# A change to a kernel

A Trainium2 kernel in Tile. Each change is traced through the code before it is run; then its result is given, and at the end why.

## The inputs

From the reference program:

~~~python
kernel_name = 'mk_xattn_ffn_d2_seqx_r4_8e1316'
~~~

The reference program's inputs, by name, type and shape:

~~~text
x: float32 [16, 112, 256]
ctx_1024: float32 [16, 375, 256]
mask_1x1xSxS2_ff0: float32 [1, 1, 112, 375]
mask_BxS_bk1: bool [16, 112]
L0_xattn_wq: float32 [256, 256]
L0_xattn_wk: float32 [256, 256]
L0_xattn_wv: float32 [256, 256]
L0_xattn_wo: float32 [256, 256]
L0_ffn_wr: float32 [8, 256]
L0_ffn_w1: float32 [8, 256, 1024]
L0_ffn_b1: float32 [8, 1024]
L0_ffn_w2: float32 [8, 1024, 256]
L0_ffn_b2: float32 [8, 256]
L1_ffn_gate_w: float32 [256, 8]
L1_ffn_w1: float32 [8, 256, 1024]
L1_ffn_w2: float32 [8, 1024, 256]
L1_ffn_w3: float32 [8, 256, 1024]
~~~

## The kernel

This version passes the check below. Parts that the changes do not touch are left out, as marked.

~~~python
from contextlib import ExitStack
import concourse.bass as bass
import concourse.tile as tile
from concourse import mybir
from concourse.masks import make_identity
from concourse._compat import with_exitstack
F32 = mybir.dt.float32
I32 = mybir.dt.int32
U32 = mybir.dt.uint32
U8 = mybir.dt.uint8
AF = mybir.ActivationFunctionType
ALU = mybir.AluOpType
AX = mybir.AxisListType
PSUM = bass.MemoryType.PSUM
DRAM = bass.MemoryType.DRAM
B, S, S2, D = 16, 112, 375, 256
H, HD = 16, 16
E, F = 8, 1024
KC = D // 128
FC = F // 128
NK, KT = 3, 125
T = B * S
TOP_K = 2
CAP = max(8, int(max(1, T * TOP_K // E) * 1.25))
NJ = CAP // S
ROWS = E * CAP
FULL = T
# ... lines 28 to 34 stand in the diff
JITTER2 = 0.02
assert CAP == NJ * S and S2 == NK * KT and CAP1 == 5 * ST and (FULL - CAP1) % (3 * ST) == 0
@with_exitstack
def xattn_ffn_kernel(ctx: ExitStack, tc: tile.TileContext, a: dict, out: bass.AP):
    nc = tc.nc
    const = ctx.enter_context(tc.tile_pool(name="const", bufs=1))
    dram = ctx.enter_context(tc.tile_pool(name="dram", bufs=1, space=DRAM))
    wpool = ctx.enter_context(tc.tile_pool(name="wpool", bufs=2))
    small = ctx.enter_context(tc.tile_pool(name="small", bufs=2))
    ident = const.tile([128, 128], F32, name="ident")
    make_identity(nc, ident)
    ones = const.tile([S, S], F32, name="ones")
    nc.gpsimd.memset(ones, 1.0)
    before = const.tile([S, S], F32, name="before")
    nc.gpsimd.affine_select(
        out=before, in_=ones, pattern=[[1, S]], compare_op=ALU.is_gt, fill=0.0, base=0, channel_multiplier=-1
    )
    iota8 = const.tile([S, E], F32, name="iota8")
# ... lines 53 to 66 stand in the diff
    bias1 = const.tile([S, B], F32, name="bias1")
    wrT = const.tile([128, KC, E], F32, name="wrT")
    gw = const.tile([128, KC, E], F32, name="gw")
    b1T = const.tile([128, E, FC], F32, name="b1T")
    mults = const.tile([S, B, TOP_K], F32, name="mults")
    dest1 = const.tile([S, B, TOP_K], I32, name="dest1")
    macc1 = const.tile([S, B + 1, E], F32, name="macc1")
    nc.gpsimd.memset(macc1[:, 0, :], 0.0)
    most = const.tile([1, 1], I32, name="most")
    def w_in(src, e, name, pool=wpool):
        t = pool.tile([128, KC, F], F32, tag="w", name=f"{name}_{e}")
        nc.sync.dma_start(out=t, in_=src[e].rearrange("(k p) f -> p k f", p=128))
        return t
    def w_out(src, e, name, pool=wpool):
# ... lines 81 to 86 stand in the diff
        nc.vector.bn_aggr(out=mv[:, j, :], in_=st)
    def rstd_of(mv, n):
        v = small.tile([S, n], F32, tag=f"var{n}", name="var")
        nc.vector.tensor_scalar(v, mv[:, :, 1], EPS, None, ALU.add)
        r = small.tile([S, n], F32, tag=f"rstd{n}", name="rstd")
        nc.vector.tensor_scalar(r.bitcast(I32), v.bitcast(I32), 1, None, ALU.arith_shift_right)
        nc.vector.tensor_scalar(r.bitcast(I32), r.bitcast(I32), -1.0, float(0x5F3759DF), ALU.mult, ALU.add)
        t = small.tile([S, n], F32, tag=f"newton{n}", name="newton")
        for _ in range(3):
            nc.gpsimd.tensor_tensor(t, r, r, ALU.mult)
            nc.gpsimd.tensor_tensor(t, t, v, ALU.mult)
            nc.gpsimd.tensor_scalar(t, t, -0.5, 1.5, ALU.mult, ALU.add)
# ... lines 99 to 106 stand in the diff
        for k in range(KC):
# ... lines 108 to 121 stand in the diff
            iota8.unsqueeze(1).unsqueeze(1).to_broadcast(full),
            num.unsqueeze(3).to_broadcast(full),
            ALU.is_equal,
# ... lines 125 to 131 stand in the diff
        return m
    def places(psum, tag, acc, t0, oh, m, n):
# ... lines 134 to 142 stand in the diff
    def scatter(name, slots, rows, src):
        inst = nc.gpsimd.indirect_dma_start(
            out=slots[:, :], out_offset=bass.IndirectOffsetOnAxis(ap=rows, axis=0), in_=src, in_offset=None
        ).ins
        if scattered[name]:
            tc.declare_no_dep(inst, group=name, reason="other rows")
# ... lines 149 to 159 stand in the diff
    c_T = [cpool.tile([128, KC, S2], F32, name=f"cT_{b}") for b in range(B)]
    with tc.tile_pool(name="aw", bufs=1) as aw, tc.tile_pool(name="ap", bufs=2) as ap, tc.tile_pool(
        name="ps_sc", bufs=4, space=PSUM
    ) as ps_sc, tc.tile_pool(name="ps_t", bufs=3, space=PSUM) as ps_t, tc.tile_pool(
        name="ps_av", bufs=1, space=PSUM
    ) as ps_av:
        wq = aw.tile([128, KC, D], F32, name="wq")
        wk = aw.tile([128, KC, D], F32, name="wk")
        wv = aw.tile([128, KC, D], F32, name="wv")
        wo = aw.tile([128, KC, D], F32, name="wo")
# ... lines 170 to 176 stand in the diff
            nc.sync.dma_start(out=c_nat[b], in_=a["ctx_1024"][b].rearrange("(c p) d -> p c d", p=KT))
        def load_x(b0, n):
            nc.sync.dma_start(out=x[:, b0 : b0 + n, :], in_=a["x"][b0 : b0 + n].rearrange("b s d -> s b d"))
        def load_w(q, t, n):
            q.dma_start(out=t, in_=a[f"L0_xattn_{n}"].rearrange("(k p) f -> p k f", p=128))
        load_c(0)
        load_w(nc.scalar, wk, "wk")
        load_x(0, 2)
        load_w(nc.scalar, wq, "wq")
        load_w(nc.sync, wv, "wv")
        nc.sync.dma_start(out=nmask, in_=a["mask_1x1xSxS2_ff0"][0, 0])
# ... lines 188 to 197 left out
        load_c(3)
        nc.sync.dma_start(out=wr_nat, in_=a["L0_ffn_wr"])
        nc.sync.dma_start(out=gw, in_=a["L1_ffn_gate_w"].rearrange("(k p) e -> p k e", p=128))
        nc.sync.dma_start(out=b1_nat, in_=a["L0_ffn_b1"].rearrange("e (k p) -> (e k) p", p=128))
        load_c(4)
        nc.sync.dma_start(out=mrow, in_=a["mask_BxS_bk1"])
        load_c(5)
        load_x(8, 4)
        for b in range(6, B):
            load_c(b)
# ... lines 208 to 223 stand in the diff
        band = ap.tile([128, 2, 4, HD], F32, tag="raw", name="band", bufs=1)
        nc.vector.tensor_copy(band, ident.rearrange("q (i p d) -> q p i d", i=4, p=2))
# ... lines 226 to 232 stand in the diff
            return ps_t.tile([128, 512], F32, tag="t", name=name)
        def context_T(b):
            for k in range(KC):
                ps = bank("ps_c")
                for c in range(NK):
                    nc.tensor.transpose(
                        ps[:, c * KT : (c + 1) * KT], c_nat[b][:, c, k * 128 : (k + 1) * 128], ident[:KT, :KT]
                    )
                if k:
                    nc.vector.tensor_copy(c_T[b][:, k, :], ps[:, :S2])
                else:
                    nc.scalar.copy(c_T[b][:, k, :], ps[:, :S2])
        def key_T(b, c):
            if c == 0:
                kTs[b] = ap.tile([128, KC, S2], F32, tag="kT", name="kT")
            ps = bank("ps_k")
            for k in range(KC):
                nc.tensor.matmul(
                    ps[:, :S2], wk[:, k, c * 128 : (c + 1) * 128], c_T[b][:, k, :], start=(k == 0), stop=(k == KC - 1)
                )
            nc.scalar.copy(kTs[b][:, c, :], ps[:, :S2])
# ... lines 254 to 268 left out
        def layer_norm1(g):
            mv = small.tile([S, QB, 2], F32, tag="mv1", name="mv1")
# ... lines 271 to 273 left out
        def normed1(g):
            mv, rstd = xn1[g]
# ... lines 276 to 285 left out
        def query_T(g):
            xnT = qTs[g]
            qT = qTs[g] = ap.tile([128, 2, KC, QB * S], F32, tag="qT", name="qT")
# ... lines 289 to 297 left out
            nc.vector.tensor_scalar(qT[:, 1], src, par[:, 1:2], None, ALU.mult)
        def queries_first(b):
            raw = raws.pop(b)
            ps = bank("ps_r")
            for n in range(NG):
                nc.tensor.transpose(ps[:S, n * 128 : (n + 1) * 128], raw[:, n, :], ident)
            src = ps[:S, :].rearrange("s (n i w) -> s n i w", n=NG, i=4)
            rs = small.tile([S, NG, 4, 1], F32, tag="rs", name="rs")
            nc.vector.reciprocal(rs, src[:, :, :, HD : HD + 1])
            o = ap.tile([S, NG, 4, HD], F32, tag="o", name="o", bufs=1)
            nc.vector.tensor_tensor(o, src[:, :, :, 0:HD], rs.to_broadcast([S, NG, 4, HD]), ALU.mult)
            raws[b] = o
        def heads_first(b):
            o = raws.pop(b).rearrange("s n i d -> s (n i d)")
            oTs[b] = ap.tile([128, KC, S], F32, tag="oT", name="oT", bufs=1)
            ps = bank("ps_u")
            for k in range(KC):
                nc.tensor.transpose(ps[:, k * S : (k + 1) * S], o[:, k * 128 : (k + 1) * 128], ident[:S, :S])
            nc.scalar.copy(oTs[b], ps[:, : KC * S].rearrange("p (k s) -> p k s", k=KC))
        def output(b):
            oT = oTs.pop(b)
            ps = bank("ps_o")
# ... lines 320 to 325 stand in the diff
        def normed2(b):
            mv, rstd = xn2[b]
            xn2[b] = normed(ap, mv, rstd, 0, x[:, b, :], "xn2", 6)
        def routing_T(b):
            xTs[b] = ap.tile([128, KC, S], F32, tag="xT", name="xT", bufs=1)
            ps = bank("ps_xT")
            for k in range(KC):
                nc.tensor.transpose(ps[:, k * S : (k + 1) * S], xn2[b][:, k * 128 : (k + 1) * 128], ident[:S, :S])
            nc.scalar.copy(xTs[b], ps[:, : KC * S].rearrange("p (k s) -> p k s", k=KC))
        def logits(b):
# ... lines 336 to 342 stand in the diff
                nc.tensor.matmul(ps[:S, :E], xT[:, k, :], wrT[:, k, :], start=(k == 0), stop=(k == KC - 1))
            nc.vector.tensor_copy(lgs[g][:, b - t0, :], ps[:S, :E])
# ... lines 345 to 371 stand in the diff
            qT, kT = qTs[b // QB], kTs[b]
            q0 = (b % QB) * S
            ps = []
            for i in range(4):
                r = slice(32 * i, 32 * i + 32)
                t = ps_sc.tile([S, S2], F32, tag="sc", name="ps_s")
                nc.tensor.matmul(t, qT[r, p, c, q0 : q0 + S], kT[r, c, :], start=True, stop=True)
                ps.append(t)
            return ps, small.tile([S, 4], F32, tag="nmx", name="nmx"), []
        def least(got, i):
            ps, nmx, ss = got
            s = ap.tile([S, S2], F32, tag="s", name="s", bufs=8)
            nc.vector.tensor_tensor_reduce(
                out=s, in0=ps[i], in1=nmask, scale=1.0, scalar=BIG, op0=ALU.add, op1=ALU.min,
                accum_out=nmx[:, i : i + 1],
            )
            ss.append(s)
        def exps(got, i):
            nc.scalar.activation(got[2][i], got[2][i], AF.Exp, bias=got[1][:, i : i + 1], scale=-1.0)
        def turn(k, got, c):
            pt = bank("ps_at")
            for i, s in enumerate(got[2]):
                nc.tensor.transpose(pt[:KT, i * S : (i + 1) * S], s[:, c * KT : (c + 1) * KT], ident[:S, :S])
            aT = ap.tile([KT, 4, S], F32, tag="aT", name="aT", bufs=4)
            src = pt[:KT, : 4 * S].rearrange("k (i s) -> k i s", i=4)
            if c == 1:
                nc.vector.tensor_copy(aT, src)
            else:
                nc.scalar.copy(aT, src)
            turned[k, c] = aT
        def weigh(k, c):
            b, n = divmod(k, NG)
            aT = turned.pop((k, c))
            if b not in avs:
                avs[b] = ps_av.tile([128, NG, S], F32, tag="av", name="av")
            for i in range(4):
                h = 8 * (n // 2) + 2 * i + n % 2
                nc.tensor.matmul(
                    avs[b][32 * i : 32 * i + 32, n, :],
                    vs[b % 2][:, c, h, :],
                    aT[:, i, :],
                    start=(c == 0),
                    stop=(c == NK - 1),
                )
            if n == NG - 1 and c == NK - 1:
                raws[b] = ap.tile([128, NG, S], F32, tag="raw", name="raw", bufs=1)
                nc.scalar.copy(raws[b], avs.pop(b))
        def small_T():
            mrow_f = ap.tile([B, S], F32, tag="raw", name="mrow_f", bufs=1)
# ... lines 421 to 427 stand in the diff
            nc.vector.tensor_copy(wrT, psr[:, : KC * E].rearrange("p (k e) -> p k e", e=E))
            psb = bank("psb")
            nc.tensor.transpose(psb[:, : E * FC], b1_nat, ident[: E * FC, : E * FC])
            nc.vector.tensor_copy(b1T, psb[:, : E * FC].rearrange("p (e k) -> p e k", k=FC))
        STEPS = NG * B
        beside = {}
        def put(step, place, f, *args):
            beside.setdefault((step, place), []).append((f, args))
        for b in range(B):
            if b:
                at = NG * (b - 1)
                put(at, 0, context_T, b)
                put(at + 1, 0, key_T, b, 0)
                put(at + 1, 2, value, b, 2, 1)
                put(at + 2, 0, key_T, b, 1)
                if b % QB == 0:
                    put(at - 3, 2, layer_norm1, b // QB)
                    put(at - 1, 0, normed1, b // QB)
                    put(at, 2, query_n, b // QB)
                    put(at + 3, 0, query_T, b // QB)
                put(at + 3, 1, value, b, 0, 2)
            at = NG * b
# ... lines 450 to 455 left out
        for g, (t0, n) in enumerate(GROUPS):
            at = NG * (t0 + n - 1) + 12
# ... lines 458 to 460 left out
        engines = {mybir.EngineType.PE, mybir.EngineType.Activation, mybir.EngineType.DVE}
        with tc.manual_schedule(engines=engines):
# ... lines 463 to 473 left out
            for step in range(max(at for at, _ in beside) + 1):
# ... lines 475 to 487 left out
                if now:
                    exps(got, 1)
                    least(got, 2)
                    least(got, 3)
                back = 2 <= step < STEPS + 2
                if back:
                    weigh(step - 2, 0)
                    weigh(step - 2, 1)
                if was:
                    turn(step - 1, was, 1)
                if now:
                    exps(got, 2)
                place(1)
                if now:
                    exps(got, 3)
                if back:
                    weigh(step - 2, 2)
                if was:
                    turn(step - 1, was, 2)
                place(2)
    HALVES = ((0, 3), (3, 2))
    with tc.tile_pool(name="fp", bufs=2) as fp, tc.tile_pool(name="fw", bufs=2) as fw, tc.tile_pool(name="ps_ft", bufs=2, space=PSUM) as ps_ft, tc.tile_pool(
# ... lines 510 to 516 stand in the diff
            after_scatters("xg", load)
# ... lines 518 to 523 stand in the diff
            for f in range(FC):
                ps = ps_fh.tile([128, 3 * S], F32, tag="h", name="ps_h")
                for k in range(KC):
                    nc.tensor.matmul(
                        ps[:, : nj * S],
                        w1[:, k, f * 128 : (f + 1) * 128],
                        xsT[:, k, j0 * S : (j0 + nj) * S],
                        start=(k == 0),
                        stop=(k == KC - 1),
                    )
                nc.scalar.activation(
# ... lines 535 to 551 stand in the diff
            (xs, b2), w1, w2 = nxt, w1_next, w2_next
            if e + 1 < E:
                nxt = load_slots(e + 1)
# ... lines 555 to 673 stand in the diff
    ) as vpool, tc.tile_pool(name="gw", bufs=2) as gwp, tc.tile_pool(name="ps_gh", bufs=2, space=PSUM) as ps_gh, tc.tile_pool(
        name="ps_gy", bufs=2, space=PSUM
    ) as ps_gy, tc.tile_pool(name="ps_gt", bufs=2, space=PSUM) as ps_gt:
        MAXT = 3
        def slots1(e, r0, nt):
            xs = gp.tile([ST, CAP1 // ST, D], F32, tag="xs", name="xs")
            row = e * FULL + r0
            load = nc.sync.dma_start(
                out=xs[:, :nt, :], in_=xg1[row : row + nt * ST, :].rearrange("(j p) d -> p j d", p=ST)
            )
            after_scatters("xg1", load)
            xT = gp.tile([128, KC, CAP1], F32, tag="xT", name="xT")
            for j in range(nt):
                ps = ps_gt.tile([128, KC, ST], F32, tag="t", name="ps_t")
                for k in range(KC):
                    nc.tensor.transpose(ps[:, k, :], xs[:, j, k * 128 : (k + 1) * 128], ident)
                nc.vector.tensor_copy(xT[:, :, j * ST : (j + 1) * ST], ps)
            return xT
        def hidden1(w1, w3, xT, j0, nt):
            n = nt * ST
            hT = gp.tile([128, FC, MAXT * ST], F32, tag="hT", name="hT")
            for f in range(FC):
# ... lines 696 to 726 left out
        pending = None
        xT = slots1(0, 0, CAP1 // ST)
        for e in range(E):
            w1, w3, w2 = weights1(e)
            xT_next = None
            for j0, nt in ((0, 3), (3, 2)):
                hT = hidden1(w1, w3, xT, j0, nt)
# ... lines 734 to 737 left out
                pending = (hT, w2, e * FULL + j0 * ST, nt)
            xT = xT_next
        result1(*pending)
        n_most = nc.values_load(most[0:1, 0:1], min_val=0, max_val=T)
        with tc.If(n_most > CAP1):
            for e in range(E):
                w1, w3, w2 = weights1(e)
                for r0 in range(CAP1, FULL, MAXT * ST):
                    hT = hidden1(w1, w3, slots1(e, r0, MAXT), 0, MAXT)
                    result1(hT, w2, e * FULL + r0, MAXT)
        for t in range(B):
            for k in range(TOP_K):
                yt = gp.tile([S, D], F32, tag="yt", name="yt", bufs=8)
                nc.gpsimd.indirect_dma_start(
                    out=yt,
                    out_offset=None,
                    in_=yg1[:, :],
                    in_offset=bass.IndirectOffsetOnAxis(ap=dest1[:, t, k : k + 1], axis=0),
# ... lines 756 to 781 left out
~~~

## The check

Each version is built for the chip and then run in the instruction-level simulator with its race detector on. The run must end, and the outputs must be finite and agree with the reference within bounds. A version can fail by a data race, a semaphore race, a deadlock, NaN or inf, wrong values, a read of memory that it has not written, or a refusal by the build. The simulator fills memory that was never written with NaN and refuses most reads of bytes that still belong to an earlier tile. Tile gives a tile its slot at its first write; tiles of one tag take their slots in the order in which the code first writes them, while other ready work may be reordered; a deadlock over slots is found when the kernel is built. The race detector takes semaphore waits and drains, with what follows from them, as order. Queue order serves between TensorE's matmuls and transposes, except in the row-tile case below; on another engine it does not order a compute instruction's write after an earlier compute instruction's read, whatever the distance. It also counts as data races, when nothing orders them, two engines on one PSUM bank and 32-partition quadrant, reads included; two matmuls from different row tiles of one tiling mode into one bank and quadrant; and two Pool instructions in which different Q7 cores both read or both write the same 16 partitions, the cores being counted from each operand's start partition. A wait on an engine's compute instruction covers its earlier compute instructions. Most reads of SBUF or PSUM bytes last written under another tensor's name are refused, padding included.

## Change 1, to the kernel above

~~~diff
--- before.py
+++ after.py
@@ -28,7 +28,8 @@
 CAP1 = 640
 ST = 128
 NG = 4
-G = 4
+GROUPS = ((0, 4), (4, 4), (8, 4), (12, 2), (14, 1), (15, 1))
+W = D + 4
 EPS = 1e-5
 NEG_BIG = 1.0e9
 BIG = 3.0e38
@@ -53,14 +54,18 @@
     nc.gpsimd.iota(iota8, pattern=[[1, E]], base=0, channel_multiplier=0, allow_small_or_imprecise_dtypes=True)
     spare = const.tile([S, 1], F32, name="spare")
     nc.gpsimd.iota(spare, pattern=[[0, 1]], base=ROWS, channel_multiplier=1, allow_small_or_imprecise_dtypes=True)
-    zeros = const.tile([128, D], F32, name="zeros")
-    nc.gpsimd.memset(zeros, 0.0)
-    xg = dram.tile([ROWS + S, D], F32, name="xg")
-    yg = dram.tile([ROWS + S, D], F32, name="yg")
+    blank = const.tile([128, W], F32, name="blank")
+    nc.gpsimd.memset(blank, 0.0)
+    nc.gpsimd.iota(
+        blank[:, W - 1 : W], pattern=[[0, 1]], base=T, channel_multiplier=1, allow_small_or_imprecise_dtypes=True
+    )
+    numbers = const.tile([S, B], F32, name="numbers")
+    nc.gpsimd.iota(numbers, pattern=[[S, B]], base=0, channel_multiplier=1, allow_small_or_imprecise_dtypes=True)
+    xg = dram.tile([ROWS + S, W], F32, name="xg")
+    xd = dram.tile([T + 128, D], F32, name="xd")
     xg1 = dram.tile([E * FULL, D], F32, name="xg1")
     yg1 = dram.tile([E * FULL, D], F32, name="yg1")
     x = const.tile([S, B, D], F32, name="x")
-    gates = const.tile([S, B, TOP_K], F32, name="gates")
     dest = const.tile([S, B, TOP_K], I32, name="dest")
     macc = const.tile([S, B + 1, E], F32, name="macc")
     nc.gpsimd.memset(macc[:, 0, :], 0.0)
@@ -81,6 +86,8 @@
         t = pool.tile([128, FC, D], F32, tag="w", name=f"{name}_{e}")
         nc.sync.dma_start(out=t, in_=src[e].rearrange("(k p) d -> p k d", p=128))
         return t
+    def of_group(n, shape, name, dtype=F32):
+        return small.tile([S, 4, *shape], dtype, tag=name, name=name, bufs=3)[:, :n]
     def stats(mv, j, xt):
         st = small.tile([S, 6], F32, tag="st", name="st")
         nc.vector.bn_stats(out=st, in_=xt)
@@ -99,8 +106,8 @@
             nc.gpsimd.tensor_tensor(r, r, t, ALU.mult)
         return r
     def normed(pool, mv, rstd, j, xt, tag, bufs=2):
-        xn = pool.tile([S, D], F32, tag=tag, name=tag, bufs=bufs)
-        nc.vector.tensor_scalar(xn, xt, mv[:, j, 0:1], rstd[:, j : j + 1], ALU.subtract, ALU.mult)
+        xn = pool.tile([S, W], F32, tag=tag, name=tag, bufs=bufs)
+        nc.vector.tensor_scalar(xn[:, :D], xt, mv[:, j, 0:1], rstd[:, j : j + 1], ALU.subtract, ALU.mult)
         return xn
     def transposed(psum, tag, dst, src):
         ps = psum.tile([128, KC, S], F32, tag=tag, name="ps_t")
@@ -108,14 +115,14 @@
             nc.tensor.transpose(ps[:, k, :], src[:, k * 128 : (k + 1) * 128], ident[:S, :S])
         nc.scalar.copy(dst, ps)
     def top2(lg, n):
-        srt = small.tile([S, n, 8], F32, tag=f"srt{n}", name="srt")
-        ind = small.tile([S, n, 8], U32, tag=f"ind{n}", name="ind")
+        srt = of_group(n, [8], "srt")
+        ind = of_group(n, [8], "ind", U32)
         for j in range(n):
             nc.vector.max(srt[:, j, :], lg[:, j, :])
             nc.vector.max_index(ind[:, j, :], srt[:, j, :], lg[:, j, :])
-        num = small.tile([S, n, TOP_K], F32, tag=f"num{n}", name="num")
+        num = of_group(n, [TOP_K], "num")
         nc.vector.tensor_copy(num, ind[:, :, 0:TOP_K])
-        oh = small.tile([S, n, TOP_K, E], F32, tag=f"oh{n}", name="oh")
+        oh = of_group(n, [TOP_K, E], "oh")
         full = [S, n, TOP_K, E]
         nc.vector.tensor_tensor(
             oh,
@@ -125,7 +132,7 @@
         )
         return srt, num, oh
     def choices(acc, t0, oh, n):
-        m = small.tile([S, n, E], F32, tag=f"m{n}", name="m")
+        m = of_group(n, [E], "m")
         nc.vector.tensor_tensor(m, oh[:, :, 0, :], oh[:, :, 1, :], ALU.add)
         for j in range(n):
             nc.vector.tensor_tensor(acc[:, t0 + j + 1, :], acc[:, t0 + j, :], m[:, j, :], ALU.add)
@@ -134,9 +141,9 @@
         psp = psum.tile([S, n, E], F32, tag=tag, name="ps_p")
         nc.tensor.matmul(psp, before, m, start=True, stop=False)
         nc.tensor.matmul(psp, ones, acc[:, t0 : t0 + n, :], start=False, stop=True)
-        pr = small.tile([S, n, TOP_K, E], F32, tag=f"pr{n}", name="pr")
+        pr = of_group(n, [TOP_K, E], "pr")
         nc.vector.tensor_tensor(pr, oh, psp.unsqueeze(2).to_broadcast([S, n, TOP_K, E]), ALU.mult)
-        pos = small.tile([S, n, TOP_K], F32, tag=f"pos{n}", name="pos")
+        pos = of_group(n, [TOP_K], "pos")
         nc.vector.tensor_reduce(pos, pr, AX.X, ALU.add)
         return pos
     scattered = {"xg": [], "xg1": []}
@@ -149,11 +156,24 @@
         tc.add_to_no_dep_group(name, inst)
         scattered[name].append(inst)
     def after_scatters(name, load):
-        for inst in scattered[name]:
+        wait_for(load.ins, scattered[name])
+    def wait_for(inst, others):
+        for other in others:
             tc.add_manual_dep(
-                load.ins, inst.name,
-                mybir.DependencyInfo(mybir.DependencyClass.Sync, mybir.DependencyReason.DATA), reason="slots",
+                inst, other.name,
+                mybir.DependencyInfo(mybir.DependencyClass.Sync, mybir.DependencyReason.DATA), reason="order",
             )
+    def add_to_tokens(name, e, total, token, y, added):
+        inst = nc.gpsimd.indirect_dma_start(
+            out=total[:, :], out_offset=bass.IndirectOffsetOnAxis(ap=token, axis=0), in_=y, in_offset=None,
+            compute_op=ALU.add,
+        ).ins
+        group = f"{name}{e}"
+        if added[-1]:
+            tc.declare_no_dep(inst, group=group, reason="other rows")
+        tc.add_to_no_dep_group(group, inst)
+        wait_for(inst, added[-2])
+        added[-1].append(inst)
     cstack = ExitStack()
     cpool = cstack.enter_context(tc.tile_pool(name="cpool", bufs=1))
     c_nat = [cpool.tile([KT, NK, D], F32, name=f"c_{b}") for b in range(B)]
@@ -170,7 +190,7 @@
         nmask = aw.tile([S, S2], F32, name="nmask")
         mrow = aw.tile([B, S], U8, name="mrow")
         wr_nat = ap.tile([E, D], F32, tag="xn2", name="wr_nat", bufs=6)
-        b1_nat = aw.tile([E * FC, 128], F32, name="b1_nat")
+        b1_nat = ap.tile([E * FC, 128], F32, tag="xT", name="b1_nat", bufs=1)
         vs = [aw.tile([KT, NK, H, 2 * HD], F32, name=f"v_{i}") for i in range(2)]
         par = aw.tile([128, 2], F32, name="par")
         def load_c(b):
@@ -208,16 +228,16 @@
             if b == 9:
                 load_x(12, 4)
         nc.sync.dma_start(
-            out=xg[0:ROWS, :].rearrange("(p r) d -> p r d", p=128),
-            in_=zeros.unsqueeze(1).to_broadcast([128, ROWS // 128, D]),
+            out=xg[0:ROWS, :].rearrange("(r p) d -> p r d", p=128),
+            in_=blank.unsqueeze(1).to_broadcast([128, ROWS // 128, W]),
         )
-        nc.sync.dma_start(out=yg[ROWS : ROWS + S, :], in_=zeros[:S, :])
+        based = [nc.sync.dma_start(out=xd[T : T + 128, :], in_=blank[:, :D]).ins]
         w1_next, w2_next = w_in(a["L0_ffn_w1"], 0, "w1"), w_out(a["L0_ffn_w2"], 0, "w2")
         for slots in (xg1, yg1):
             for e in range(E):
                 nc.sync.dma_start(
                     out=slots[e * FULL : (e + 1) * FULL, :].rearrange("(p r) d -> p r d", p=128),
-                    in_=zeros.unsqueeze(1).to_broadcast([128, FULL // 128, D]),
+                    in_=blank[:, :D].unsqueeze(1).to_broadcast([128, FULL // 128, D]),
                 )
         for v in vs:
             nc.gpsimd.memset(v, 1.0)
@@ -226,7 +246,6 @@
         nc.vector.tensor_reduce(par, band.rearrange("q p i d -> q p (i d)"), AX.X, ALU.add)
         nc.vector.tensor_scalar(par, par, -1.0 / HD**0.5, None, ALU.mult)
         QB = 2
-        GROUPS = ((0, 4), (4, 4), (8, 4), (12, 2), (14, 1), (15, 1))
         group_of = {b: g for g, (t0, n) in enumerate(GROUPS) for b in range(t0, t0 + n)}
         qTs, kTs, avs, raws, oTs, xTs, xn1, xn2, lgs, routed, turned = ({} for _ in range(11))
         def bank(name):
@@ -320,6 +339,7 @@
             for k in range(KC):
                 nc.tensor.matmul(ps[:S, :D], oT[:, k, :], wo[:, k, :], start=(k == 0), stop=(k == KC - 1))
             nc.vector.tensor_tensor(x[:, b, :], ps[:S, :D], x[:, b, :], ALU.add)
+            based.append(nc.sync.dma_start(out=xd[b * S : (b + 1) * S, :], in_=x[:, b, :]).ins)
             mv = small.tile([S, 1, 2], F32, tag="mv2", name="mv2")
             stats(mv, 0, x[:, b, :])
             xn2[b] = mv, rstd_of(mv, 1)
@@ -336,7 +356,7 @@
             g = group_of[b]
             t0, n = GROUPS[g]
             if b == t0:
-                lgs[g] = small.tile([S, n, E], F32, tag=f"lg{n}", name="lg")
+                lgs[g] = of_group(n, [E], "lg")
             xT = xTs.pop(b)
             ps = bank("ps_l")
             for k in range(KC):
@@ -345,27 +365,34 @@
         def route_a(g):
             t0, n = GROUPS[g]
             srt, num, oh = top2(lgs.pop(g), n)
-            routed[g] = srt, num, oh, choices(macc, t0, oh, n)
+            e2 = of_group(n, [], "e2")
+            nc.vector.tensor_tensor(e2, srt[:, :, 1], srt[:, :, 0], ALU.subtract)
+            nc.scalar.activation(e2, e2, AF.Exp)
+            m = choices(macc, t0, oh, n)
+            info = of_group(n, [W - D], "info")
+            den = of_group(n, [], "den")
+            nc.vector.tensor_scalar(den, e2, 1.0, None, ALU.add)
+            nc.vector.reciprocal(den, den)
+            nc.vector.tensor_tensor(info[:, :, 0], e2, den, ALU.mult)
+            nc.vector.tensor_tensor(info[:, :, 1], den, info[:, :, 0], ALU.subtract)
+            nc.vector.tensor_copy(info[:, :, 2], num[:, :, 0])
+            nc.vector.tensor_copy(info[:, :, 3], numbers[:, t0 : t0 + n])
+            for j in range(n):
+                nc.scalar.copy(xn2[t0 + j][:, D:W], info[:, j, :])
+            routed[g] = num, oh, m
         def route_b(g):
             t0, n = GROUPS[g]
-            srt, num, oh, m = routed.pop(g)
+            num, oh, m = routed.pop(g)
             pos = places(ps_t, "t", macc, t0, oh, m, n)
-            keep = small.tile([S, n, TOP_K], F32, tag=f"keep{n}", name="keep")
+            keep = of_group(n, [TOP_K], "keep")
             nc.vector.tensor_scalar(keep, pos, float(CAP), None, ALU.is_lt)
-            row = small.tile([S, n, TOP_K], F32, tag=f"row{n}", name="row")
+            row = of_group(n, [TOP_K], "row")
             nc.vector.scalar_tensor_tensor(row, num, float(CAP), pos, ALU.mult, ALU.add)
             nc.vector.scalar_tensor_tensor(row, row, spare, keep, ALU.subtract, ALU.mult)
             nc.vector.tensor_scalar(dest[:, t0 : t0 + n, :], row, spare, None, ALU.add)
             for j in range(n):
                 for k in range(TOP_K):
                     scatter("xg", xg, dest[:, t0 + j, k : k + 1], xn2[t0 + j])
-            e2 = small.tile([S, n], F32, tag=f"e2{n}", name="e2")
-            nc.vector.tensor_tensor(e2, srt[:, :, 1], srt[:, :, 0], ALU.subtract)
-            nc.scalar.activation(e2, e2, AF.Exp)
-            den = small.tile([S, n], F32, tag=f"den{n}", name="den")
-            nc.vector.tensor_scalar(den, e2, 1.0, None, ALU.add)
-            nc.vector.reciprocal(gates[:, t0 : t0 + n, 0], den)
-            nc.vector.tensor_tensor(gates[:, t0 : t0 + n, 1], e2, gates[:, t0 : t0 + n, 0], ALU.mult)
         def scores(k):
             b, n = divmod(k, NG)
             c, p = n // 2, n % 2
@@ -421,7 +448,7 @@
             nc.vector.tensor_copy(mrow_f, mrow)
             psm = bank("psm")
             nc.tensor.transpose(psm[:S, :B], mrow_f, ident[:B, :B])
-            nc.vector.tensor_scalar(bias1, psm[:S, :B], NEG_BIG, -NEG_BIG, ALU.mult, ALU.add)
+            nc.vector.tensor_scalar(bias1, psm[:S, :B], -NEG_BIG, NEG_BIG, ALU.mult, ALU.add)
             psr = bank("psr")
             for k in range(KC):
                 nc.tensor.transpose(psr[:, k * E : (k + 1) * E], wr_nat[:, k * 128 : (k + 1) * 128], ident[:E, :E])
@@ -510,7 +537,7 @@
         name="ps_fh", bufs=3, space=PSUM
     ) as ps_fh, tc.tile_pool(name="ps_fy", bufs=2, space=PSUM) as ps_fy:
         def load_slots(e):
-            t = fp.tile([S, NJ, D], F32, tag="xs", name="xs")
+            t = fp.tile([S, NJ, W], F32, tag="xs", name="xs")
             load = nc.sync.dma_start(
                 out=t, in_=xg[e * CAP : (e + 1) * CAP, :].rearrange("(j p) d -> p j d", p=S)
             )
@@ -518,6 +545,13 @@
             b2 = fp.tile([S, D], F32, tag="b2", name="b2")
             nc.sync.dma_start(out=b2, in_=a["L0_ffn_b2"][e : e + 1, :].to_broadcast([S, D]))
             return t, b2
+        def weights_of(xs, e):
+            gate = fp.tile([S, NJ], F32, tag="gate", name="gate", bufs=3)
+            nc.vector.scalar_tensor_tensor(gate, xs[:, :, D + 2], float(e), xs[:, :, D + 1], ALU.is_equal, ALU.mult)
+            nc.vector.tensor_tensor(gate, gate, xs[:, :, D], ALU.add)
+            token = fp.tile([S, NJ], I32, tag="token", name="token", bufs=3)
+            nc.vector.tensor_copy(token, xs[:, :, D + 3])
+            return gate, token
         def hidden0(xsT, w1, e, half):
             j0, nj = HALVES[half]
             hT = fp.tile([128, FC, 3 * S], F32, tag="hT", name="hT")
@@ -535,17 +569,21 @@
                     hT[:, f, : nj * S], ps[:, : nj * S], AF.Gelu_apprx_tanh, bias=b1T[:, e, f : f + 1]
                 )
             return hT
-        def result0(hT, w2, b2, y, half):
+        added = [based]
+        def result0(e, hT, w2, b2, half, gate, token):
             j0, nj = HALVES[half]
+            if half == 0:
+                added.append([])
             for j in range(nj):
                 ps = ps_fy.tile([S, D], F32, tag="y", name="ps_y")
                 for f in range(FC):
                     nc.tensor.matmul(
                         ps, hT[:, f, j * S : (j + 1) * S], w2[:, f, :], start=(f == 0), stop=(f == FC - 1)
                     )
-                nc.vector.tensor_tensor(y[:, j0 + j, :], ps, b2, ALU.add)
-        def store0(e, y):
-            nc.sync.dma_start(out=yg[e * CAP : (e + 1) * CAP, :].rearrange("(j p) d -> p j d", p=S), in_=y)
+                y = fp.tile([S, D], F32, tag="y", name="y", bufs=4)
+                nc.vector.tensor_tensor(y, ps, b2, ALU.add)
+                nc.vector.tensor_scalar(y, y, gate[:, j0 + j : j0 + j + 1], None, ALU.mult)
+                add_to_tokens("xd", e, xd, token[:, j0 + j : j0 + j + 1], y, added)
         nxt = load_slots(0)
         pending = None
         for e in range(E):
@@ -555,119 +593,187 @@
                 pool = wpool if e % 2 else fw
                 w1_next = w_in(a["L0_ffn_w1"], e + 1, "w1", pool)
                 w2_next = w_out(a["L0_ffn_w2"], e + 1, "w2", pool)
+            gate, token = weights_of(xs, e)
             xsT = fp.tile([128, KC, CAP], F32, tag="xsT", name="xsT")
             for j in range(NJ):
                 ps = ps_ft.tile([128, KC, S], F32, tag="t", name="ps_t")
                 for k in range(KC):
                     nc.tensor.transpose(ps[:, k, :], xs[:, j, k * 128 : (k + 1) * 128], ident[:S, :S])
                 nc.vector.tensor_copy(xsT[:, :, j * S : (j + 1) * S], ps)
-            y = fp.tile([S, NJ, D], F32, tag="y", name="y")
             for half in range(2):
                 hT = hidden0(xsT, w1, e, half)
                 if pending is not None:
-                    result0(*pending[0])
-                    if pending[1] is not None:
-                        store0(*pending[1])
-                pending = ((hT, w2, b2, y, half), (e, y) if half else None)
-        result0(*pending[0])
-        store0(*pending[1])
+                    result0(*pending)
+                pending = (e, hT, w2, b2, half, gate, token)
+        result0(*pending)
     with tc.tile_pool(name="bp", bufs=2) as bp, tc.tile_pool(name="ps_bs", bufs=2, space=PSUM) as ps_bs, tc.tile_pool(
         name="ps_bt", bufs=3, space=PSUM
     ) as ps_bt, tc.tile_pool(name="ps_bo", bufs=2, space=PSUM) as ps_bo, tc.tile_pool(
         name="ps_bl", bufs=1, space=PSUM
     ) as ps_bl:
-        def combine(t):
-            for k in range(TOP_K):
-                yt = bp.tile([S, D], F32, tag="yt", name="yt", bufs=6)
-                nc.gpsimd.indirect_dma_start(
-                    out=yt,
-                    out_offset=None,
-                    in_=yg[:, :],
-                    in_offset=bass.IndirectOffsetOnAxis(ap=dest[:, t, k : k + 1], axis=0),
-                )
-                nc.vector.scalar_tensor_tensor(
-                    x[:, t, :], yt, gates[:, t, k : k + 1], x[:, t, :], ALU.mult, ALU.add
-                )
-        def route1(g):
-            rstd = rstd_of(mv4s[g], G)
-            psl = ps_bl.tile([S, G, E], F32, tag="l", name="ps_l")
-            xns = []
-            for j in range(G):
-                b = g * G + j
-                xn = normed(bp, mv4s[g], rstd, j, x[:, b, :], "xn2", 6)
-                xns.append(xn)
-                xT = bp.tile([128, KC, S], F32, tag="xT", name="xT")
-                transposed(ps_bt, "t", xT, xn)
-                for k in range(KC):
-                    nc.tensor.matmul(
-                        psl[:, j, :], xT[:, k, :], gw[:, k, :], start=(k == 0), stop=(k == KC - 1)
-                    )
-            lg = small.tile([S, G, E], F32, tag="lg", name="lg")
-            nc.vector.tensor_copy(lg, psl)
-            srt, num, oh = top2(lg, G)
-            full = [S, G, TOP_K, E]
+        LOADS = ((0, 1), (1, 3), (4, 4), (8, 4), (12, 4))
+        for t0, n in LOADS:
+            load = nc.sync.dma_start(
+                out=x[:, t0 : t0 + n, :], in_=xd[t0 * S : (t0 + n) * S, :].rearrange("(b s) d -> s b d", s=S)
+            )
+            wait_for(load.ins, added[-1])
+        norm3, xn3, qTs, ss, aTs, pos_ = {}, {}, {}, {}, {}, {}
+        mv4s, norm4, xn4, xT4, lgs, routed = {}, {}, {}, {}, {}, {}
+        group_of = {b: g for g, (t0, n) in enumerate(GROUPS) for b in range(t0, t0 + n)}
+        def layer_norm3(i):
+            t0, n = LOADS[i]
+            mv = bp.tile([S, n, 2], F32, tag=f"mv3{n}", name="mv3")
+            for j in range(n):
+                stats(mv, j, x[:, t0 + j, :])
+            rstd = rstd_of(mv, n)
+            for j in range(n):
+                norm3[t0 + j] = mv, rstd, j
+        def normed3(b):
+            xn3[b] = normed(bp, *norm3.pop(b), x[:, b, :], "xn3", 3)
+        def query(b):
+            xn = xn3.pop(b)
+            ps = ps_bt.tile([128, 512], F32, tag="t", name="ps_q")
+            for k in range(KC):
+                nc.tensor.transpose(ps[:, k * S : (k + 1) * S], xn[:, k * 128 : (k + 1) * 128], ident[:S, :S])
+            qTs[b] = bp.tile([128, KC, S], F32, tag="qT", name="qT")
+            nc.scalar.activation(
+                qTs[b], ps[:, : KC * S].rearrange("p (k s) -> p k s", k=KC), AF.Copy, scale=-1.0 / D**0.5
+            )
+        def scores(b):
+            qT = qTs.pop(b)
+            ps = ps_bs.tile([S, S2], F32, tag="s", name="ps_s")
+            for k in range(KC):
+                nc.tensor.matmul(ps, qT[:, k, :], c_T[b][:, k, :], start=(k == 0), stop=(k == KC - 1))
+            s = bp.tile([S, S2], F32, tag="s", name="s", bufs=3)
+            nm = small.tile([S, 1], F32, tag="nm", name="nm", bufs=3)
+            nc.vector.tensor_tensor_reduce(
+                out=s, in0=ps, in1=bias1[:, b : b + 1].to_broadcast([S, S2]), scale=1.0, scalar=BIG,
+                op0=ALU.add, op1=ALU.min, accum_out=nm,
+            )
+            ss[b] = s, nm, small.tile([S, 1], F32, tag="sm", name="sm", bufs=4)
+        def exps(b):
+            s, nm, sm = ss[b]
+            nc.scalar.activation(s, s, AF.Exp, bias=nm, scale=-1.0, accum_out=sm)
+        def turn(b):
+            s, _, sm = ss.pop(b)
+            ps = ps_bt.tile([128, 512], F32, tag="t", name="ps_at")
+            for c in range(NK):
+                nc.tensor.transpose(ps[:KT, c * S : (c + 1) * S], s[:, c * KT : (c + 1) * KT], ident[:S, :S])
+            aT = bp.tile([KT, NK, S], F32, tag="aT", name="aT", bufs=3)
+            nc.scalar.copy(aT, ps[:KT, : NK * S].rearrange("k (c s) -> k c s", c=NK))
+            aTs[b] = aT, sm
+        def weigh(b):
+            aT, sm = aTs.pop(b)
+            po = ps_bo.tile([S, D], F32, tag="o", name="ps_o")
+            for c in range(NK):
+                nc.tensor.matmul(po, aT[:, c, :], c_nat[b][:, c, :], start=(c == 0), stop=(c == NK - 1))
+            pos_[b] = po, sm
+        def finish(b):
+            po, sm = pos_.pop(b)
+            rs = small.tile([S, 1], F32, tag="rs", name="rs")
+            nc.vector.reciprocal(rs, sm)
+            nc.vector.scalar_tensor_tensor(x[:, b, :], po, rs, x[:, b, :], ALU.mult, ALU.add)
+            g = group_of[b]
+            t0, n = GROUPS[g]
+            if b == t0:
+                mv4s[g] = bp.tile([S, n, 2], F32, tag=f"mv4{n}", name="mv4")
+            stats(mv4s[g], b - t0, x[:, b, :])
+            if b == t0 + n - 1:
+                norm4[g] = rstd_of(mv4s[g], n)
+        def normed4(b):
+            g = group_of[b]
+            xn4[b] = normed(bp, mv4s[g], norm4[g], b - GROUPS[g][0], x[:, b, :], "xn4", 9)
+        def routing_T(b):
+            ps = ps_bt.tile([128, 512], F32, tag="t", name="ps_xT")
+            for k in range(KC):
+                nc.tensor.transpose(ps[:, k * S : (k + 1) * S], xn4[b][:, k * 128 : (k + 1) * 128], ident[:S, :S])
+            xT4[b] = bp.tile([128, KC, S], F32, tag="xT", name="xT", bufs=3)
+            nc.scalar.copy(xT4[b], ps[:, : KC * S].rearrange("p (k s) -> p k s", k=KC))
+        def logits(b):
+            g = group_of[b]
+            t0, n = GROUPS[g]
+            if b == t0:
+                lgs[g] = of_group(n, [E], "lg")
+            xT = xT4.pop(b)
+            ps = ps_bl.tile([S, 4 * E], F32, tag="l", name="ps_l")
+            for k in range(KC):
+                nc.tensor.matmul(ps[:, :E], xT[:, k, :], gw[:, k, :], start=(k == 0), stop=(k == KC - 1))
+            nc.scalar.copy(lgs[g][:, b - t0, :], ps[:, :E])
+        def route_a(g):
+            t0, n = GROUPS[g]
+            lg = lgs.pop(g)
+            srt, num, oh = top2(lg, n)
+            routed[g] = lg, srt, num, oh, choices(macc1, t0, oh, n)
+        def route_b(g):
+            t0, n = GROUPS[g]
+            lg, srt, num, oh, m = routed[g]
+            pos = places(ps_bl, "l", macc1, t0, oh, m, n)
+            nc.vector.scalar_tensor_tensor(dest1[:, t0 : t0 + n, :], num, float(FULL), pos, ALU.mult, ALU.add)
+            for j in range(n):
+                for k in range(TOP_K):
+                    scatter("xg1", xg1, dest1[:, t0 + j, k : k + 1], xn4[t0 + j][:, :D])
+        def route_c(g):
+            t0, n = GROUPS[g]
+            lg, srt, num, oh, m = routed.pop(g)
+            full = [S, n, TOP_K, E]
             thr = srt[:, :, 0:TOP_K].unsqueeze(3).to_broadcast(full)
-            ab = small.tile([S, G, E], F32, tag="ab", name="ab")
+            ab = of_group(n, [E], "ab")
             nc.vector.scalar_tensor_tensor(ab, lg, -1.0, lg, ALU.mult, ALU.max)
-            f = small.tile(full, F32, tag="f", name="f")
+            f = of_group(n, [TOP_K, E], "f")
             nc.vector.tensor_tensor(f, ab.unsqueeze(2).to_broadcast(full), thr, ALU.max)
-            d = small.tile(full, F32, tag="d", name="d")
+            d = of_group(n, [TOP_K, E], "d")
             nc.vector.tensor_tensor(d, thr, lg.unsqueeze(2).to_broadcast(full), ALU.subtract)
-            keep = small.tile(full, F32, tag="keep1", name="keep")
+            keep = of_group(n, [TOP_K, E], "keep1")
             nc.vector.scalar_tensor_tensor(keep, f, JITTER2, d, ALU.mult, ALU.is_ge)
             nc.vector.tensor_tensor(keep[:, :, 1, :], keep[:, :, 1, :], oh[:, :, 0, :], ALU.is_gt)
             nc.vector.tensor_scalar(d, d, 0.0, None, ALU.max)
             nc.scalar.activation(d, d, AF.Exp, scale=-1.0)
             nc.vector.tensor_tensor(d, d, keep, ALU.mult)
-            t0 = g * G
-            mult = mults[:, t0 : t0 + G, :]
+            mult = mults[:, t0 : t0 + n, :]
             nc.vector.tensor_reduce(mult, d, AX.X, ALU.add)
             nc.vector.reciprocal(mult, mult)
-            pos = places(ps_bl, "l", macc1, t0, oh, choices(macc1, t0, oh, G), G)
-            nc.vector.scalar_tensor_tensor(dest1[:, t0 : t0 + G, :], num, float(FULL), pos, ALU.mult, ALU.add)
-            for j in range(G):
-                for k in range(TOP_K):
-                    scatter("xg1", xg1, dest1[:, t0 + j, k : k + 1], xns[j])
-        def attend(b, qT):
-            ps = ps_bs.tile([S, S2], F32, tag="s", name="ps_s")
-            for k in range(KC):
-                nc.tensor.matmul(ps, qT[:, k, :], c_T[b][:, k, :], start=(k == 0), stop=(k == KC - 1))
-            s = bp.tile([S, S2], F32, tag="s", name="s", bufs=3)
-            nc.vector.tensor_scalar(s, ps, 1.0 / D**0.5, bias1[:, b : b + 1], ALU.mult, ALU.add)
-            nm = small.tile([S, 1], F32, tag="nm", name="nm")
-            nc.vector.tensor_reduce(nm, s, AX.X, ALU.max, negate=True)
-            sm = small.tile([S, 1], F32, tag="sm", name="sm")
-            nc.scalar.activation(s, s, AF.Exp, bias=nm, accum_out=sm)
-            rs = small.tile([S, 1], F32, tag="rs", name="rs")
-            nc.vector.reciprocal(rs, sm)
-            pt = ps_bt.tile([KT, NK, S], F32, tag="t", name="ps_at")
-            for c in range(NK):
-                nc.tensor.transpose(pt[:, c, :], s[:, c * KT : (c + 1) * KT], ident[:S, :S])
-            aT = bp.tile([KT, NK, S], F32, tag="aT", name="aT")
-            nc.vector.tensor_copy(aT, pt)
-            po = ps_bo.tile([S, D], F32, tag="o", name="ps_o")
-            for c in range(NK):
-                nc.tensor.matmul(po, aT[:, c, :], c_nat[b][:, c, :], start=(c == 0), stop=(c == NK - 1))
-            nc.vector.scalar_tensor_tensor(x[:, b, :], po, rs, x[:, b, :], ALU.mult, ALU.add)
-        mv4s = {}
-        for g in range(B // G):
-            mv4s[g] = bp.tile([S, G, 2], F32, tag="mv4", name="mv4")
-            mv3 = small.tile([S, G, 2], F32, tag="mv", name="mv3")
-            for j in range(G):
-                combine(g * G + j)
-                stats(mv3, j, x[:, g * G + j, :])
-            rstd = rstd_of(mv3, G)
-            for j in range(G):
-                b = g * G + j
-                xn = normed(bp, mv3, rstd, j, x[:, b, :], "xn")
-                qT = bp.tile([128, KC, S], F32, tag="qT", name="qT")
-                transposed(ps_bt, "t", qT, xn)
-                attend(b, qT)
-                stats(mv4s[g], j, x[:, b, :])
-            route1(g)
-        pst = ps_bl.tile([S, G, E], F32, tag="l", name="ps_n")
-        nc.tensor.matmul(pst[:, 0, :], ones, macc1[:, B, :], start=True, stop=True)
-        nc.vector.tensor_reduce(most, pst[0:1, 0, :], AX.X, ALU.max)
+        beside = {}
+        def put(step, f, *args):
+            beside.setdefault(step, []).append((f, args))
+        for i, (t0, n) in enumerate(LOADS):
+            if t0 >= 4:
+                put(t0 - 4, layer_norm3, i)
+        for g, (t0, n) in enumerate(GROUPS):
+            at = t0 + n - 1 + (4 if n > 2 else 3)
+            for j in range(n):
+                put(at + j // 2, normed4, t0 + j)
+                put(at + 1 + j // 2, routing_T, t0 + j)
+                put(at + 2 + j // 2, logits, t0 + j)
+            at += 2 + (n - 1) // 2
+            put(at + 1, route_a, g)
+            put(at + 2, route_b, g)
+            put(at + 3, route_c, g)
+        engines = {mybir.EngineType.PE, mybir.EngineType.Activation, mybir.EngineType.DVE}
+        with tc.manual_schedule(engines=engines):
+            layer_norm3(0)
+            layer_norm3(1)
+            normed3(0)
+            query(0)
+            for step in range(max(beside) + 1):
+                if step < B:
+                    scores(step)
+                if step + 1 < B:
+                    normed3(step + 1)
+                if 1 <= step <= B:
+                    turn(step - 1)
+                if 2 <= step < B + 2:
+                    weigh(step - 2)
+                if step + 1 < B:
+                    query(step + 1)
+                if step < B:
+                    exps(step)
+                if 2 <= step < B + 2:
+                    finish(step - 2)
+                for f, args in beside.get(step, ()):
+                    f(*args)
+            pst = ps_bl.tile([S, 4 * E], F32, tag="l", name="ps_n")
+            nc.tensor.matmul(pst[:, :E], ones, macc1[:, B, :], start=True, stop=True)
+            nc.vector.tensor_reduce(most, pst[0:1, :E], AX.X, ALU.max)
     cstack.close()
     with tc.tile_pool(name="gp", bufs=2) as gp, tc.tile_pool(
         name="vpool", bufs=2
~~~

### Trace

1. The diff, in order.
 - Constants: `GROUPS` replaces `G`; `W = D + 4` = 260.
 - Setup: `blank` [128, 260] replaces `zeros`; `numbers` [S, 16]; `xg` rows widen to W; `xd` [T+128, D] replaces `yg`; `gates` goes.
 - Helpers: `of_group` (pool `small`, bufs=3), `normed` to width W, `top2`, `choices`, `places` retagged; `wait_for`, `add_to_tokens` added.
 - Phase 1: `b1_nat` moves to tag "xT", bufs=1; the xg fill is interleaved by row; `xd` gets x after `output`; `route_a` writes four info columns; the sign of `bias1` flips.
 - FFN 0: slots of width W, gate and token from columns D..D+3, accumulate DMAs into `xd`.
 - Phase B: `x` reloaded from `xd`; a hand-ordered pipeline over `layer_norm3`, `scores`, `finish`, `normed4`, `route_a/b/c` under `manual_schedule`.

2. Sizes. T = 1792, T*2//8 = 448, CAP = 560, NJ = 5, ROWS = 4480, ROWS//128 = 35. The fill `"(r p) d -> p r d"` gives row r*128+p the token 1792+p, and `xd` has 1920 rows, so filler tokens stay in bounds. `blank`'s last column comes from iota after the memset, both on Pool with the same partitions; Tile tracks that dependency.

3. Are the tokens of one accumulate DMA unique? A slice j holds 112 consecutive slot rows; fillers differ mod 128, and real tokens choose an expert once. Unique within a DMA. Across the five DMAs of an expert, filler rows run from the count to 559; with a count below 432 two fillers share a row of `xd`, while `declare_no_dep` removes the order between these DMAs. The Trainium skill's DMA page says an accumulate reads its destination and writes it later with nothing holding the bytes. The added values are 0 there (gate columns are 0), but a race is possible; it depends on the drawn routing. Left as possible.

4. Gate arithmetic. Column 0 = e2/(1+e2) = g2, column 1 = g1-g2, column 2 = first expert. For the first expert, (g1-g2)+g2 = g1; for the second, g2. Correct. Filler: 0*... + 0 = 0.

5. `xn2` columns D..W: `nc.scalar.copy(xn2[t0 + j][:, D:W], info[:, j, :])` writes them in `route_a`, and the scatter of the full tile is in `route_b`. All 260 columns have a writer before the scatter reads them.

6. Sign change: s' = qk*(-1/16) + (1-mask)*1e9, min taken, then Exp(-s' + min). This equals exp(s - max). Correct. `ps` is the only PSUM tensor input of that VectorE instruction.

7. Phase B, tag "xT", bufs=3. At step 17 group 2 writes j=2,3 and group 3 writes two more: four live tiles. The fourth copy on ScalarE needs group 2's j=2 tile, released by a TensorE matmul at step 18. Does TensorE need that fourth copy first? `ps_l` is free after the copy of j=1, which ScalarE issues earlier in step 17. So TensorE goes on; there is no cycle.

8. Tag "lg", bufs=3. Group 5 writes at step 20 on ScalarE, with groups 2, 3, 4 holding slots. Group 2's last reader is the subtraction into `d` in `route_c(2)`, step 21, on VectorE, ahead of its Exp. VectorE does not need the blocked copy to reach it. The engines differ, so this resolves.

9. Which tiles come from `rstd_of`? `r = small.tile([S, n], F32, tag=f"rstd{n}", name="rstd")`, pool `small` with bufs=2. Both `layer_norm3` and `finish` call it. For n = 4 both use the tag "rstd4". Earlier phase-1 calls visible use n = 1, and `mv1` has QB = 2.

10. First writes of "rstd4", by hand.
 - `put(t0 - 4, layer_norm3, i)` puts LOADS[2] = (4, 4) at step 0: rstd A, slot 0. It is read by `normed3(4)` to `normed3(7)`. Since `normed3(step + 1)` is issued at each step, those are steps 3, 4, 5, 6.
 - LOADS[3] = (8, 4) is at step 4: rstd B, slot 1, read at steps 7 to 10.
 - Step 5: `finish(step - 2)` = `finish(3)`. Group 0 is (0, 4), so `b == t0 + n - 1` holds and `norm4[0] = rstd_of(mv4s[0], 4)` runs: rstd C.

11. Can C get a slot at step 5? A has one reader left, `normed3(7)` at step 6; B has all four left. C's first write is `nc.vector.tensor_scalar(r.bitcast(I32), v.bitcast(I32), 1, None, ALU.arith_shift_right)` on VectorE. A's last reader is `nc.vector.tensor_scalar(xn[:, :D], ..., rstd[:, j : j + 1], ...)`, also on VectorE.

12. Could the scheduler move `normed3(7)` ahead of C's write? `engines = {PE, Activation, DVE}` and `with tc.manual_schedule(engines=engines)` fix VectorE in code order. C's write waits for A's release, and A's release waits behind C's write on the same engine. In steps 7 and 8 the needed release was on a different engine; here it is not. This is a cycle over slots, independent of data and timing.

13. Do other tags save or change it? `var4` and `newton4` are freed inside the call. `mv34` has two bufs in `bp`, with LOADS[4] at step 8 after A's use at step 6: fine. `mv44` is separate. `s` (bufs=3), `sm` (4) and `aT` (3) have at most three live. `xn4` with 9: group 3's second tile at step 16 waits for group 1's scatters, issued earlier in step 16: fine.

14. Weighing. The filler-row collision of step 3 is possible and would show only in a run. The "rstd4" cycle at steps 5 and 6 of phase B is certain on every schedule that keeps the VectorE order, and it is met while building. The forecast is a slot deadlock found by the build.

Verdict before the run: it deadlocks (chance of passing: 4 in 100).

### Result

The version deadlocked.

~~~text
DeadlockException: Deadlock detected!
Tile v1_2_8938 (needed by I-8939, InstDMACopy from kernel.py::83) is waiting for a slot of tag 'w' of pool 'wpool' (bufs=2); all of that tag's slots are held by v1_0_8502, v3_0_8504.
Tile rstd_7474 (needed by I-7475, InstTensorScalarPtr from kernel.py::99) is waiting for a slot of tag 'rstd4' of pool 'small' (bufs=2); all of that tag's slots are held by rstd_7279, rstd_7425.
If the tiles on a line above must be live at the same time, raise bufs= for their tag or give some of them another tag.
  line 884, in kernel: with tile.TileContext(nc) as tc:
~~~

## Trying a fix

Steps 10 to 12 found this fault: `rstd_7474` is their C, and `rstd_7279` and `rstd_7425`, which hold both slots of 'rstd4', are A and B. The 'w' line is likely a follower. `r` needs a third slot for n = 4.

~~~diff
--- before.py
+++ after.py
@@ -96,5 +96,5 @@
         v = small.tile([S, n], F32, tag=f"var{n}", name="var")
         nc.vector.tensor_scalar(v, mv[:, :, 1], EPS, None, ALU.add)
-        r = small.tile([S, n], F32, tag=f"rstd{n}", name="rstd")
+        r = small.tile([S, n], F32, tag=f"rstd{n}", name="rstd", bufs=3 if n == 4 else 2)
         nc.vector.tensor_scalar(r.bitcast(I32), v.bitcast(I32), 1, None, ALU.arith_shift_right)
         nc.vector.tensor_scalar(r.bitcast(I32), r.bitcast(I32), -1.0, float(0x5F3759DF), ALU.mult, ALU.add)
~~~

At most three 'rstd4' tiles live together: A, B, C at step 5; B, C, D at step 8; B, D, E at step 9. A third slot closes the cycle. It takes 32 padded bytes per partition. Tags "lg" and "xT" resolve across engines. The larger risk is hidden: unordered accumulates of one expert may meet on filler rows of `xd` when its count is below 432. Chance of passing: 62 in 100.

The patched version failed with a data race.

~~~text
RaceCondition: Single-core race (core 0)
READ(xd_85) without proper synchronization with prior op WRITE(xd_85) that updates DMASW0_49 to 96, but this READ only waited on DMASW0_49 >= 80. Both are SDMA packets (numbered per (queue, engine) ring, over the whole run, in the order their producers registered them): prior is packet #40 on SWDGE queue 0 (qPoolDynamic) engine 10; current is packet #41 on SWDGE queue 0 (qPoolDynamic) engine 13: different SDMA engines of one queue, and nothing but a waited semaphore orders packets across engines. Remedy: wait the earlier DMA's semaphore before issuing the later one, or keep every packet of one [cut]
[cut]
~~~

### A second try, on top of the first

The first fault is gone: the build ends, and the race that it hid shows; the message's tail is cut. Both packets belong to DMAs on the Pool queue touching `xd`, so accumulates. If the Pool DMAs take eight semaphores in turn, 32 scatters bring each to 64, add 0 brings one to 80, add 8 to 96. Add 8 is expert 1's slice 3; a reader that waited only for 80 is likely slice 4. Step 3 gives the rows: slots i and i + 128 of an expert carry one filler token, while `declare_no_dep` claims "other rows" and `wait_for(inst, added[-2])` orders only against the expert before. Each add must wait for its own expert's earlier ones. Distinct fillers would need 560 spare rows and new arithmetic; dropping the false claim is smaller.

~~~diff
--- before.py
+++ after.py
@@ -169,9 +169,5 @@
             compute_op=ALU.add,
         ).ins
-        group = f"{name}{e}"
-        if added[-1]:
-            tc.declare_no_dep(inst, group=group, reason="other rows")
-        tc.add_to_no_dep_group(group, inst)
-        wait_for(inst, added[-2])
+        wait_for(inst, added[-2] + added[-1])
         added[-1].append(inst)
     cstack = ExitStack()
~~~

Every add now waits for the completion of all earlier adds of its expert and of the expert before, so no accumulate reads `xd` while another may still write it, whatever the routing. The dependencies point only backwards, and no earlier add waits for a later one, directly or through a slot of `y`, so they close no cycle, and no memory is added. The loads of `x` wait for the last expert. What is left is a fault further on, in phase B or the second FFN, that the race hid. Chance of passing: 80 in 100.

The patched version passed the check.

The pass confirms that ordering one expert's adds ends the race, after a first try that had ended the slot deadlock; neither was run on a chip. It does not confirm the second try's likely slices and semaphore counts. The patch cures the fault by giving up the overlap of one expert's five adds. That "Each add must wait" holds only while fillers repeat; the 128 numbers in `blank`'s last column are distinct already, but the fill of `xg` repeats them every 128 rows. A fill that numbers each expert's 560 slots apart, with a longer `xd`, would keep the overlap.

## Why change 1 failed

Tile gives a tile its slot at its first write, and `manual_schedule` holds VectorE to code order. A release that stands later on VectorE than the write waiting for it can therefore never come. The first rule is the stated slot behaviour; the message confirms the cycle.

Before the change, the results of `rstd_of` with n = 4 did not overlap in code order. Each was read by its `normed` calls before the next call, in `route1` or in the next group, and phase B had no `manual_schedule`.

The runs showed a second fault. The Trainium skill's DMA page says that an accumulate reads its destination and writes it later, with nothing holding the bytes between. Two accumulates that may share a row thus need order between them, such as a wait on the earlier one's semaphore, if every addition is to be kept, and the check asks for order whatever value is added. Here the rows that can be shared lie at T and above in `xd`; they only receive zeros and no load reads them, so a lost addition there would not change the outputs. Before the change there was no accumulate here: `store0` wrote slot rows to `yg`, and `combine` gathered them and added on VectorE.

On a chip. The build stops while the instructions are being ordered, so no program exists and nothing reaches a chip.

On a chip. The build stops while the instructions are being ordered, so no program exists and nothing reaches a chip.

The trace in hindsight. Steps 9 to 12 decided the deadlock. The patched version leaves the "xT", "lg" and "xn4" tags of steps 7, 8 and 13 unchanged and builds, which agrees with those closures. Step 9 covers phase 1 only by visible calls, as the body of `layer_norm1` is left out; the message's two holders fit the trace all the same. Step 3 left the filler collision as possible, and the second run, where a read of `xd` raced with a write, bears it out. Its bound of 432 recounts correctly: rows count and count + 128 must both be at most 559. The build stopped first in the failing version, so step 14 rightly put the deadlock ahead of it.

To carry over. When a change puts engines under `manual_schedule`, list every caller of a helper that allocates from one shared tag, and count the tiles live at each first write. If the needed release comes later on the same engine as that write, the order is a cycle; if it comes on another engine, follow whether that engine must wait for the write. When a change declares that accumulates touch other rows, check the filler rows as well as the real ones.
